# A change to a kernel

A Trainium2 kernel in raw Bass. Each change is traced through the code before it is run; then its result is given, and at the end why.

## The inputs

From the reference program:

~~~python
kernel_name = 'mk_adj_resnorm_d4_adj_r2_b6daa0'
~~~

The reference program's inputs, by name, type and shape:

~~~text
x: float32 [32, 256, 384]
adj: bool [32, 256, 256]
L0_gnn_W: float32 [12, 384, 32]
L0_gnn_b: float32 [32]
L0_gnn_w_src: float32 [12, 32, 1]
L0_gnn_w_dst: float32 [12, 32, 1]
L0_gnn_H_w: float32 [384, 384]
L0_gnn_H_b: float32 [384]
L1_gnn_Wq: float32 [384, 384]
L1_gnn_bq: float32 [384]
L1_gnn_Wk: float32 [384, 384]
L1_gnn_bk: float32 [384]
L1_gnn_Wv: float32 [384, 384]
L1_gnn_bv: float32 [384]
L1_gnn_Wf: float32 [384, 384]
L1_gnn_bf: float32 [384]
L2_gnn_Wq: float32 [384, 384]
L2_gnn_bq: float32 [384]
L2_gnn_Wk: float32 [384, 384]
L2_gnn_bk: float32 [384]
L2_gnn_Wv: float32 [384, 384]
L2_gnn_bv: float32 [384]
L2_gnn_Wf: float32 [384, 384]
L2_gnn_bf: float32 [384]
L3_gnn_Wq: float32 [384, 384]
L3_gnn_bq: float32 [384]
L3_gnn_Wk: float32 [384, 384]
L3_gnn_bk: float32 [384]
L3_gnn_Wv: float32 [384, 384]
L3_gnn_bv: float32 [384]
L3_gnn_Wf: float32 [384, 384]
L3_gnn_bf: float32 [384]
~~~

## The kernel

This version passes the check below. Parts that the changes do not touch are left out, as marked.

~~~python
import concourse.bass as bass
from concourse import mybir
from contextlib import ExitStack
F32 = mybir.dt.float32
F32R = mybir.dt.float32r
BF16 = mybir.dt.bfloat16
U8 = mybir.dt.uint8
ALU = mybir.AluOpType
ACT = mybir.ActivationFunctionType
P = 128
B, N, D = 32, 256, 384
NT = N // P
DC = D // P
HALVES = B // 2
EPS = 1e-5
GAT_HEADS, GAT_DIM = 12, 32
HEADS, HEAD_DIM = 6, 64
LAYERS = 3
NEG = -9000000000000000.0
MASKED_GAT = -1e30
BIG = 3e38
START = 4
def at(per_unit, half, u, n):
    return half * (2 * per_unit) + (u * per_unit + n + START)
def start(eng, *sems):
    for s in sems:
        eng.sem_inc(s, START)
def f32(ap):
    return ap.bitcast(F32)
def every_slot(eng, first, slot):
    last = first + (HALVES - 1)
    slot(None, (first, 0), None)
    slot((first, 0), (first, 1), None)
    with eng.Fori(0, HALVES - 1) as pair:
        half = first + pair
        slot((half, 1), (half + 1, 0), (half, 0))
        slot((half + 1, 0), (half + 1, 1), (half, 1))
    slot((last, 1), None, (last, 0))
    slot(None, None, (last, 1))
def behind(cur, prev, heads, j, lag):
    unit, h = (cur, j - lag) if j >= lag else (prev, j - lag + heads)
    return (*unit, h) if unit else None
def held(eng, sem, value, passed):
    eng.wait_ge(sem, value)
    eng.sem_inc(passed, 1)
def product(pe, out, a, b, first=True, last=True):
    pe.matmul(out, a[1], b[0], start=first, stop=False)
    pe.matmul(out, a[0], b[1], start=False, stop=False)
    return pe.matmul(out, a[0], b[0], start=False, stop=last)
def gat_phase(nc, x, adj, y, w, w_sd, b_row, hb_rows, ident_dram, sel_dram, fold_dram):
    STEPS = 9
    GROUPS = GAT_HEADS // 2
    with ExitStack() as ctx:
        def sb(name, shape, dt=F32):
            return ctx.enter_context(nc.sbuf_tensor("g_" + name, shape, dt))
        def sem(name):
            return ctx.enter_context(nc.semaphore("g_" + name))
        x_sb = [sb(f"x{p}", [P, NT, D]) for p in range(2)]
        adj_sb = [sb(f"adj{p}", [P, NT, N], U8) for p in range(2)]
        mask = [sb(f"mask{p}", [P, NT, N], BF16) for p in range(2)]
        w_stage = sb("w_stage", [P, 2, DC, D])
        w_hi, w_lo = sb("w_hi", [P, 2, DC, D], F32R), sb("w_lo", [P, 2, DC, D], F32R)
        sd_stage = sb("sd_stage", [P, DC, P])
        sd_hi, sd_lo = sb("sd_hi", [P, DC, P], F32R), sb("sd_lo", [P, DC, P], F32R)
        b_sb = sb("b", [P, D])
        hb_stage, hb_hi, hb = sb("hb_stage", [2 * 32, D]), sb("hb_hi", [2 * 32, D], F32R), sb("hb", [2 * 32, D], F32R)
        ones = sb("ones", [2 * 32, P], F32R)
        ident = sb("ident", [P, P])
        ident_bf = sb("ident_bf", [P, P], BF16)
        sel = sb("sel", [P, 2, GAT_HEADS])
        fold = sb("fold", [P, 2 * GAT_DIM])
        sel_dst = sb("sel_dst", [P, GAT_HEADS, P], F32R)
        sel_src = sb("sel_src", [P, GAT_HEADS, N], F32R)
        half_neg = sb("half_neg", [P, NT])
        xt_hi, xt_lo = sb("xt_hi", [P, DC, N], F32R), sb("xt_lo", [P, DC, N], F32R)
        th = sb("th", [P, NT, D])
        tt_hi, tt_lo = sb("tt_hi", [P, DC, N], F32R), sb("tt_lo", [P, DC, N], F32R)
        sd = [sb(f"sd{p}", [P, N], F32R) for p in range(2)]
        h_split = [sb(f"h_split{p}", [P, NT, GAT_HEADS, P], F32R) for p in range(2)]
        gate = [sb(f"gate{p}", [P, NT, D]) for p in range(2)]
        v_sb = sb("v", [P, 3, NT, N])
        exps = sb("exps", [P, 4, NT, N])
        nmax = sb("nmax", [P, 2, GAT_HEADS, NT])
        sums = sb("sums", [P, 2, GAT_HEADS, NT])
        recs = sb("recs", [P, 2, GAT_HEADS, NT])
        pt_hi, pt_lo = sb("pt_hi", [P, 3, NT, N], F32R), sb("pt_lo", [P, 3, NT, N], F32R)
        ct = [sb(f"ct{p}", [P, GROUPS, N]) for p in range(2)]
        cx = sb("cx", [P, NT, D])
        ce = sb("ce", [P, NT, D])
        residual = [sb(f"residual{p}", [P, NT, D]) for p in range(2)]
        mix = sb("mix", [P, NT, D])
        stats = sb("stats", [P, NT, 6])
        mv = sb("mv", [P, NT, 2])
        var = sb("var", [P, NT])
        rstd = sb("rstd", [P, NT])
        out_sb = [sb(f"out{p}", [P, NT, D]) for p in range(2)]
        z_ps = [ctx.enter_context(nc.psum_tensor(f"g_z{i}", [P, NT, N], F32)) for i in range(2)]
        pt_ps = [ctx.enter_context(nc.psum_tensor(f"g_pt{i}", [P, NT, N], F32)) for i in range(2)]
        cx_ps = [ctx.enter_context(nc.psum_tensor(f"g_cx{i}", [P, 512], F32)) for i in range(2)]
        pj_ps = [ctx.enter_context(nc.psum_tensor(f"g_pj{i}", [P, 512], F32)) for i in range(2)]
        passed = sem("passed")
        x_loaded = [sem(f"x_loaded{p}") for p in range(2)]
        stored = [sem(f"stored{p}") for p in range(2)]
        consts_loaded = sem("consts_loaded")
        consts_ready, zeros_ready, half_ready = sem("consts_ready"), sem("zeros_ready"), sem("half_ready")
        w_hi_done, w_split, hb_ready = sem("w_hi_done"), sem("w_split"), sem("hb_ready")
        mask_ready, x_share, x_used = sem("mask_ready"), sem("x_share"), sem("x_used")
        pj_made = sem("pj_made")
        pj_hi = sem("pj_hi")
        hi_copied = sem("hi_copied")
        pj_read = sem("pj_read")
        back_made, back_read = sem("back_made"), sem("back_read")
        scores, lrelu, maxed = sem("scores"), sem("lrelu"), sem("maxed")
        exped, inverted = sem("exped"), sem("inverted")
        transposed, pt_hi_done, pt_split = sem("transposed"), sem("pt_hi_done"), sem("pt_split")
        contexts, ctx_read, ctx_bias, ctx_min, ctx_exp, elu_done = (
            sem("contexts"), sem("ctx_read"), sem("ctx_bias"), sem("ctx_min"), sem("ctx_exp"), sem("elu_done"))
        gate_done = sem("gate_done")
        gated, summed, bn, aggr = sem("gated"), sem("summed"), sem("bn"), sem("aggr")
        var_eps, rstd_done, ln_done = sem("var_eps"), sem("rstd_done"), sem("ln_done")
        X, H, TT, G, SD, LAST = 0, 2, 4, 6, 7, 8
        ALL = tuple(range(DC))
        PE_PLAN = {0: [(X, ALL)], 1: [], 2: [(X + 1, ALL)], 3: [(H, (0, 1))], 4: [(H, (2,))], 5: [(H + 1, (0, 1))], 6: [(H + 1, (2,))],
                   7: [(TT, ALL)], 8: [(TT + 1, ALL)], 9: [(G, ALL)], 10: [(SD, ALL)], 11: [(LAST, ALL)]}
        PLAN = {j: k for j, made in PE_PLAN.items() for k, chunks in made if DC - 1 in chunks}
        BACK_PLAN = {4: 0, 5: 1}
        BANK = {X: 0, X + 1: 1, H: 0, H + 1: 0, TT: 1, TT + 1: 0, G: 1, SD: 0, LAST: 1}
        HI_STEPS = {H: 1, H + 1: 2, SD: 3}
        READ_STEPS = {X: 1, X + 1: 2, H: 3, H + 1: 4, TT: 5, TT + 1: 6, SD: 7}
        COPY_STEPS = {X: 1, X + 1: 2, TT: 3, TT + 1: 4}
        T_LAG, C_LAG = 2, 4
        def step(half, u, k):
            return at(STEPS, half, u, k)
        def reads(half, u, k):
            return at(len(READ_STEPS), half, u, READ_STEPS[k])
        def pj_bank(k):
            return pj_ps[BANK[k]]
        back_bank = pj_ps[1]
        block = ctx.enter_context(nc.Block())
        @block.sync
        def _(sp):
            def load(half, u):
                s = half * 2 + u
                sp.dma_start(x_sb[u][:, :, :], x[bass.ds(s, 1), :, :].rearrange("o (t p) d -> p (o t) d", p=P)).then_inc(x_loaded[u], 16)
                sp.dma_start(adj_sb[u][:, :, :], adj[bass.ds(s, 1), :, :].rearrange("o (t p) d -> p (o t) d", p=P)).then_inc(x_loaded[u], 16)
            def store(half, u):
                held(sp, ln_done, at(NT, half, u, NT), passed)
                sp.dma_start(y[bass.ds(half * 2 + u, 1), :, :].rearrange("o (t p) d -> p (o t) d", p=P), out_sb[u][:, :, :]).then_inc(stored[u], 16)
            start(sp, *stored)
            load(0, 0)
            for tile, source in ((ident, ident_dram), (sel, sel_dram), (fold, fold_dram), (w_stage, w), (sd_stage, w_sd), (hb_stage, hb_rows)):
                sp.dma_start(tile[:], source).then_inc(consts_loaded, 16)
            sp.dma_start(b_sb[:, :], b_row.partition_broadcast(P)).then_inc(consts_loaded, 16)
            load(0, 1)
            def load_again(half, u):
                held(sp, x_used, at(1, half, u, 1), passed)
                load(half + 1, u)
            load_again(0, 0)
            load_again(0, 1)
            store(0, 0)
            with sp.Fori(0, HALVES - 2) as i:
                load_again(i + 1, 0)
                store(i, 1)
                load_again(i + 1, 1)
                store(i + 1, 0)
            store(HALVES - 2, 1)
            store(HALVES - 1, 0)
            store(HALVES - 1, 1)
            for u in range(2):
                sp.wait_ge(stored[u], 16 * HALVES + START)
        @block.gpsimd
        def _(pool):
            start(pool, mask_ready, x_share, x_used, ctx_bias, summed, rstd_done, var_eps, ln_done)
            pool.memset(half_neg[:, :], -0.5).then_inc(half_ready, 1)
            for p in range(2):
                pool.memset(f32(h_split[p][:, :, :, :]), 0.0).then_inc(zeros_ready, 1)
            def make_mask(half, u, prev):
                if prev:
                    pool.wait_ge(scores, at(GAT_HEADS, *prev, GAT_HEADS))
                held(pool, x_loaded[u], half * 32 + 32, passed)
                pool.tensor_scalar(mask[u][:, :, :], adj_sb[u][:, :, :], -1.0, -MASKED_GAT, ALU.add, ALU.mult).then_inc(mask_ready, 1)
            def inverse_std(half, u, eps):
                held(pool, aggr, at(NT, half, u, NT), passed)
                pool.tensor_scalar(var[:, :], mv[:, :, 1], eps, None, ALU.add).then_inc(var_eps, 1)
                pool.wait_ge(var_eps, at(1, half, u, 1))
                pool.tensor_tensor(rstd[:, :], var[:, :], half_neg[:, :], ALU.pow).then_inc(rstd_done, 1)
            def add_bias(half, u):
                for t in range(NT):
                    pool.wait_ge(back_read, at(NT, half, u, t + 1))
                    last = pool.tensor_tensor(cx[:, t, :], cx[:, t, :], b_sb[:, :], ALU.add)
                last.then_inc(ctx_bias, 1)
            def total(half, u):
                held(pool, gated, at(1, half, u, 1), passed)
                pool.tensor_tensor(mix[:, :, :], mix[:, :, :], residual[u][:, :, :], ALU.add).then_inc(summed, 1)
            def share_of_x(half, u):
                pool.wait_ge(summed, at(1, half, u, -1))
                held(pool, gate_done, at(NT, half, u, NT), passed)
                pool.tensor_scalar(residual[u][:, :, :], gate[u][:, :, :], -1.0, 3.0, ALU.mult, ALU.add).then_inc(x_share, 1)
                pool.wait_ge(x_share, at(1, half, u, 1))
                pool.tensor_tensor(residual[u][:, :, :], residual[u][:, :, :], x_sb[u][:, :, :], ALU.mult).then_inc(x_used, 1)
            def layer_norm(half, u):
                pool.wait_ge(stored[u], half * 16 + START)
                held(pool, rstd_done, at(1, half, u, 1), passed)
                for t in range(NT):
                    pool.tensor_scalar(out_sb[u][:, t, :], mix[:, t, :], mv[:, t, 0:1], rstd[:, t:t + 1], ALU.subtract, ALU.mult).then_inc(ln_done, 1)
            def slot(cur, nxt, prev):
                for j in range(GAT_HEADS):
                    if nxt and j == 2:
                        make_mask(*nxt, prev)
                    if cur and j == 4:
                        share_of_x(*cur)
                    if prev and j == 6:
                        add_bias(*prev)
                    if prev and j == 9:
                        total(*prev)
                    if prev and j == 11:
                        inverse_std(*prev, 4 * EPS)
                        layer_norm(*prev)
            pool.wait_ge(half_ready, 1)
            every_slot(pool, 0, slot)
        def parts(u, t):
            g = h_split[u][:, t, :, :].rearrange("p (c b) n -> p c (b n)", b=2)
            firsts = (0, P + 2 * GAT_DIM)
            return [(g[:, :, f:f + GAT_DIM], g[:, :, f + GAT_DIM:f + 2 * GAT_DIM]) for f in firsts]
        @block.scalar
        def _(act):
# ... lines 227 to 250 left out
            def gate_tanh(half, u, k):
                t = 0 if k == G else 1
                act.wait_ge(x_used, at(1, half, u, -1))
                act.wait_ge(gated, at(1, half, u, -1))
                act.wait_ge(pj_made, step(half, u, k) + 1)
                act.activation(gate[u][:, t, :], pj_bank(k)[:, 0:D], ACT.Tanh, scale=0.5).then_inc(gate_done, 1)
            def slot(cur, nxt, prev):
                for j in range(GAT_HEADS):
                    if cur:
                        act.wait_ge(scores, at(GAT_HEADS, *cur, j + 1))
                        act.wait_ge(exped, at(GAT_HEADS, *cur, j - 2))
                        act.activation(v_sb[:, j % 3], z_ps[j % 2][:, :, :], ACT.Relu, scale=-0.8).then_inc(lrelu, 1)
                    if head := behind(cur, prev, GAT_HEADS, j, 1):
                        half, u, h = head
                        act.wait_ge(maxed, at(GAT_HEADS, half, u, h + 1))
                        act.wait_ge(transposed, at(GAT_HEADS, half, u, h - 3))
                        for t in range(NT):
                            last = act.activation(exps[:, h % 4, t, :], v_sb[:, h % 3, t, :], ACT.Exp, scale=-1.0,
                                                  bias=nmax[:, u, h, t:t + 1], accum_out=sums[:, u, h, t:t + 1])
                        last.then_inc(exped, 1)
                    if nxt and PLAN.get(j) in HI_STEPS:
                        hi_of_step(*nxt, PLAN[j], prev)
                    if head := behind(cur, prev, GAT_HEADS, j, T_LAG):
                        half, u, h = head
                        act.wait_ge(transposed, at(GAT_HEADS, half, u, h + 1))
                        act.wait_ge(contexts, at(GAT_HEADS, half, u, h - 2))
                        act.activation(pt_hi[:, h % 3], pt_ps[h % 2][:, :, :], ACT.Identity).then_inc(pt_hi_done, 1)
                    head = behind(cur, prev, GAT_HEADS, j, C_LAG)
                    if head and head[2] % 2 == 1:
                        half, u, h = head
                        c = h // 2
                        act.wait_ge(contexts, at(GAT_HEADS, half, u, h + 1))
                        act.activation(ct[u][:, c, :], cx_ps[c % 2][:, 0:N], ACT.Identity).then_inc(ctx_read, 1)
                    if prev and j == 8:
                        act.wait_ge(ctx_min, at(1, *prev, 1))
                        act.activation(ce[:, :, :], ce[:, :, :], ACT.Exp).then_inc(ctx_exp, 1)
                    if nxt and PLAN.get(j) in (G, LAST):
                        gate_tanh(*nxt, PLAN[j])
            every_slot(act, 0, slot)
        @block.vector
        def _(dve):
# ... lines 292 to 303 left out
            def lo_of_step(half, u, k):
                ps = pj_bank(k)
                if k in COPY_STEPS:
                    hi, lo, first = (xt_hi, xt_lo, X) if k < H else (tt_hi, tt_lo, TT)
                    cols = slice((k - first) * P, (k - first + 1) * P)
                    src = ps[:, 0:D].rearrange("p (c n) -> p c n", c=DC)
                    dve.wait_ge(pj_made, step(half, u, k) + 1)
                    dve.tensor_copy(hi[:, :, cols], src).then_inc(hi_copied, 1)
                    dve.wait_ge(hi_copied, at(len(COPY_STEPS), half, u, COPY_STEPS[k]))
                    dve.tensor_tensor(lo[:, :, cols], src, f32(hi[:, :, cols]), ALU.subtract).then_inc(pj_read, 1)
                    return
                dve.wait_ge(pj_hi, at(len(HI_STEPS), half, u, HI_STEPS[k]))
                if k in (H, H + 1):
                    src = ps[:, 0:D].rearrange("p (c b e) -> p c b e", b=2, e=GAT_DIM)
                    for b, (hi, lo) in enumerate(parts(u, k - H)):
                        last = dve.tensor_tensor(lo, src[:, :, b, :], f32(hi), ALU.subtract)
                    last.then_inc(pj_read, 1)
                elif k == SD:
                    for q in (1, 3):
                        rows = slice(32 * q, 32 * q + 32)
                        last = dve.tensor_tensor(sd[u][rows, :], ps[rows, 0:N], f32(sd[u][rows, :]), ALU.subtract)
                    last.then_inc(pj_read, 1)
            def invert(half, u):
                dve.wait_ge(exped, at(GAT_HEADS, half, u, GAT_HEADS))
                dve.reciprocal(recs[:, u, :, :], sums[:, u, :, :]).then_inc(inverted, 1)
            def divide(half, u, t):
                dve.wait_ge(inverted, at(1, half, u, 1))
                dve.wait_ge(back_made, at(NT, half, u, t + 1))
                dve.tensor_tensor(cx[:, t, :].rearrange("p (h e) -> p h e", e=GAT_DIM),
                                  back_bank[:, 0:D].rearrange("p (h e) -> p h e", e=GAT_DIM),
                                  recs[:, u, :, t].unsqueeze(2).to_broadcast([P, GAT_HEADS, GAT_DIM]), ALU.mult).then_inc(back_read, 1)
            def elu_argument(half, u):
                dve.wait_ge(ctx_bias, at(1, half, u, 1))
                dve.tensor_scalar(ce[:, :, :], cx[:, :, :], 0.0, None, ALU.min).then_inc(ctx_min, 1)
            def elu_and_gate(half, u):
                dve.wait_ge(ctx_exp, at(1, half, u, 1))
                dve.scalar_tensor_tensor(cx[:, :, :], ce[:, :, :], -1.0, cx[:, :, :], ALU.add, ALU.max).then_inc(elu_done, 1)
                dve.wait_ge(elu_done, at(1, half, u, 1))
                dve.wait_ge(ln_done, at(NT, half, u, 0))
                dve.scalar_tensor_tensor(mix[:, :, :], gate[u][:, :, :], 1.0, cx[:, :, :], ALU.add, ALU.mult).then_inc(gated, 1)
            def statistics(half, u):
                dve.wait_ge(summed, at(1, half, u, 1))
                for t in range(NT):
                    dve.bn_stats(stats[:, t, :], mix[:, t, :]).then_inc(bn, 1)
                for t in range(NT):
                    held(dve, bn, at(NT, half, u, t + 1), passed)
                    dve.bn_aggr(mv[:, t, :], stats[:, t, :]).then_inc(aggr, 1)
            def slot(cur, nxt, prev):
                for j in range(GAT_HEADS):
                    if cur:
                        held(dve, lrelu, at(GAT_HEADS, *cur, j + 1), passed)
                        for t in range(NT):
                            last = dve.tensor_tensor_reduce(
                                out=v_sb[:, j % 3, t, :], in0=z_ps[j % 2][:, t, :], in1=v_sb[:, j % 3, t, :], scale=-1.0,
                                scalar=BIG, op0=ALU.add, op1=ALU.min, accum_out=nmax[:, cur[1], j, t:t + 1])
                        last.then_inc(maxed, 1)
                    if prev and j - 1 in BACK_PLAN:
                        divide(*prev, BACK_PLAN[j - 1])
                    if prev and j == 9:
                        elu_and_gate(*prev)
                    if nxt and PLAN.get(j) in READ_STEPS:
                        lo_of_step(*nxt, PLAN[j])
                    if head := behind(cur, prev, GAT_HEADS, j, T_LAG):
                        half, u, h = head
                        dve.wait_ge(pt_hi_done, at(GAT_HEADS, half, u, h + 1))
                        dve.tensor_tensor(pt_lo[:, h % 3], pt_ps[h % 2][:, :, :], f32(pt_hi[:, h % 3]), ALU.subtract).then_inc(pt_split, 1)
                    if prev and j == 2:
                        invert(*prev)
                    if prev and j == 7:
                        elu_argument(*prev)
                    if prev and j == 11:
                        statistics(*prev)
            every_slot(dve, 0, slot)
        @block.tensor
        def _(pe):
            start(pe, pj_made, back_made, scores, transposed, contexts)
            def make_step(half, u, k, chunks):
# ... lines 381 to 396 left out
                elif k in (H, H + 1, G, LAST):
# ... lines 398 to 400 left out
                    for c in chunks:
                        last = product(pe, ps[:, 0:D], (xt_hi[:, c, rows], xt_lo[:, c, rows]), (w_hi[:, m, c, :], w_lo[:, m, c, :]),
                                       first=c == 0, last=m == 0 and c == DC - 1)
                    if m == 1 and DC - 1 in chunks:
                        last = pe.matmul(ps[:, 0:D], ones[:, :], hb[:, :], start=False, stop=True)
# ... lines 406 to 409 left out
                else:
                    for c in chunks:
                        last = product(pe, ps[:, 0:N], (sd_hi[:, c, :], sd_lo[:, c, :]), (tt_hi[:, c, :], tt_lo[:, c, :]),
                                       first=c == 0, last=c == DC - 1)
                if DC - 1 in chunks:
                    last.then_inc(pj_made, 1)
            def make_back(half, u, t, cur, nxt):
                if t == 0:
                    pe.wait_ge(ctx_read, at(GROUPS, half, u, GROUPS))
                    if nxt:
                        pe.wait_ge(pj_read, reads(*nxt, X + 1))
                    else:
                        pe.wait_ge(gate_done, at(NT, *(cur or (half, u)), NT))
                else:
                    pe.wait_ge(back_read, at(NT, half, u, t))
                for c in range(GROUPS):
                    last = pe.matmul(back_bank[:, c * 2 * GAT_DIM:(c + 1) * 2 * GAT_DIM], ct[u][:, c, t * P:(t + 1) * P], fold[:, :], start=True, stop=True)
                last.then_inc(back_made, 1)
            def slot(cur, nxt, prev):
                for j in range(GAT_HEADS):
                    if cur:
                        half, u = cur
                        if j == 0:
                            pe.wait_ge(pj_read, reads(half, u, SD))
                            pe.wait_ge(mask_ready, at(1, half, u, 1))
                        pe.wait_ge(maxed, at(GAT_HEADS, half, u, j - 1))
                        for t in range(NT):
                            z = z_ps[j % 2][:, t, :]
                            pe.matmul(z, sel_dst[:, j, :], sd[u][:, :], start=True, stop=False)
                            pe.matmul(z, sd[u][:, t * P:(t + 1) * P], sel_src[:, j, :], start=False, stop=False)
                            last = pe.matmul(z, ident_bf[:, :], mask[u][:, t, :], start=False, stop=True)
                        last.then_inc(scores, 1)
                    for k, chunks in PE_PLAN[j] if nxt else ():
                        make_step(*nxt, k, chunks)
                    if head := behind(cur, prev, GAT_HEADS, j, T_LAG):
                        half, u, h = head
                        pe.wait_ge(exped, at(GAT_HEADS, half, u, h + 1))
                        pe.wait_ge(pt_split, at(GAT_HEADS, half, u, h - 1))
                        for t in range(NT):
                            for kt in range(NT):
                                last = pe.transpose(pt_ps[h % 2][:, kt, t * P:(t + 1) * P], exps[:, h % 4, t, kt * P:(kt + 1) * P], ident[:, :])
                        last.then_inc(transposed, 1)
                    if head := behind(cur, prev, GAT_HEADS, j, C_LAG):
                        half, u, h = head
                        c = h // 2
                        pe.wait_ge(pt_split, at(GAT_HEADS, half, u, h + 1))
                        if h % 2 == 0:
                            pe.wait_ge(ctx_read, at(GROUPS, half, u, c - 1))
                        for kt in range(NT):
                            for part in (pt_lo, pt_hi):
                                last = pe.matmul(cx_ps[c % 2][:, 0:N], h_split[u][:, kt, h, :], part[:, h % 3, kt, :],
                                                 start=h % 2 == 0 and kt == 0 and part is pt_lo,
                                                 stop=h % 2 == 1 and kt == NT - 1 and part is pt_hi)
                        last.then_inc(contexts, 1)
                    if prev and j in BACK_PLAN:
                        make_back(*prev, BACK_PLAN[j], cur, nxt)
# ... lines 466 to 468 left out
            pe.wait_ge(hb_ready, 1)
            every_slot(pe, 0, slot)
def attention_phase(nc, y, adj, w, b_col, b_row, ident_dram):
    STEPS = 7
    Q, K, V, O = range(4)
    with ExitStack() as ctx:
        def sb(name, shape, dt=F32):
            return ctx.enter_context(nc.sbuf_tensor("a_" + name, shape, dt))
        def sem(name):
            return ctx.enter_context(nc.semaphore("a_" + name))
# ... lines 479 to 507 left out
        s_ps = [ctx.enter_context(nc.psum_tensor(f"a_s{i}", [P, NT, N], F32)) for i in range(2)]
        pt_ps = [ctx.enter_context(nc.psum_tensor(f"a_pt{i}", [P, NT, N], F32)) for i in range(2)]
        cx_ps = [ctx.enter_context(nc.psum_tensor(f"a_cx{i}", [P, 512], F32)) for i in range(2)]
        pj_ps = [ctx.enter_context(nc.psum_tensor(f"a_pj{i}", [P, 512], F32)) for i in range(2)]
# ... lines 512 to 516 left out
        w_hi_done, w_split, b_ready = sem("w_hi_done"), sem("w_split"), sem("b_ready")
        mask_ready, x_biased = sem("mask_ready"), sem("x_biased")
        pj_made = sem("pj_made")
        pj_hi = sem("pj_hi")
# ... lines 521 to 529 left out
        X, C, VS = 0, 2, 5
        HI_STEPS = VS
        BACK_AT = VS
        PLAN = {0: X, 2: C + 1, 3: C + 2, 5: VS + 1}
        LATE_PLAN = {0: X + 1, 1: C, 4: VS}
        BACK_PLAN, LATE_BACK_PLAN = {4: 1}, {3: 0}
        T_LAG, C_LAG = 2, 3
        W_DMAS = 3 * 16
        def step(half, u, k):
            return at(STEPS, half, u, k)
        def pj_bank(u, k):
            return pj_ps[(u + 1 + k) % 2]
        def back_bank(u, t):
            return pj_ps[(u + 1 + BACK_AT + t) % 2]
        def head_rows(h):
            return slice((h % 2) * HEAD_DIM, (h % 2 + 1) * HEAD_DIM)
        def samples(half, u):
            return y[bass.ds(half * 2 + u, 1), :, :].rearrange("o (t p) d -> p (o t) d", p=P)
        block = ctx.enter_context(nc.Block())
        def layers(eng, begin, slot):
            with eng.Fori(0, LAYERS) as layer:
                begin(layer)
                every_slot(eng, layer * HALVES, slot)
        @block.sync
        def _(sp):
            def load(pair, u):
                sp.dma_start(x_sb[u][:, :, :], samples(pair, u)).then_inc(x_loaded[u], 16)
                sp.dma_start(adj_sb[u][:, :, :], adj[bass.ds(pair * 2 + u, 1), :, :].rearrange("o (t p) d -> p (o t) d", p=P)).then_inc(x_loaded[u], 16)
            def load_weights(layer):
                sp.dma_start(w_stage[:, :, :, :], w[bass.ds(layer, 1), :, :].rearrange("o p n -> p (o n)").rearrange("p (m c n) -> p m c n", m=4, c=DC)).then_inc(w_loaded, 16)
                sp.dma_start(bc_stage[:, :, :], b_col[bass.ds(layer, 1), :, :].rearrange("o p n -> p (o n)").rearrange("p (m c) -> p m c", m=3)).then_inc(w_loaded, 16)
                sp.dma_start(br_stage[:, :], b_row[bass.ds(layer, 1), :].rearrange("o n -> (o n)").partition_broadcast(P)).then_inc(w_loaded, 16)
            def store(half, pair, u):
                held(sp, ln_done, at(NT, half, u, NT), passed)
                sp.dma_start(samples(pair, u), out_sb[u][:, :, :]).then_inc(stored[u], 16)
            def load_again(half, u, pair):
                held(sp, x_biased, at(1, half, u, 1), passed)
                load(pair, u)
            def layer_samples(layer, more):
                first = layer * HALVES
                for u in range(2):
                    load_again(first, u, 1)
                with sp.Fori(0, HALVES - 2) as pair:
                    for u in range(2):
                        load_again(first + pair + 1, u, pair + 2)
                        store(first + pair, pair, u)
                for u in range(2):
                    if more:
                        load_again(first + (HALVES - 1), u, 0)
                    store(first + (HALVES - 2), HALVES - 2, u)
                for u in range(2):
                    store(first + (HALVES - 1), HALVES - 1, u)
            start(sp, *stored)
            sp.dma_start(ident[:, :], ident_dram).then_inc(ident_loaded, 16)
            load(0, 0)
            load_weights(0)
            load(0, 1)
            with sp.Fori(0, LAYERS - 1) as layer:
                held(sp, w_split, layer * 4 + 4, passed)
                held(sp, b_ready, layer + 1, passed)
# ... lines 590 to 592 left out
            for u in range(2):
                sp.wait_ge(stored[u], 16 * HALVES * LAYERS + START)
        @block.gpsimd
        def _(pool):
            start(pool, mask_ready, x_biased, v_split, rstd_done, var_eps, ln_done)
            pool.memset(half_neg[:, :], -0.5).then_inc(half_ready, 1)
            for p in range(2):
                pool.memset(f32(v_hi[p][:, :, :, :]), 0.0).then_inc(zeros_ready, 1)
                pool.memset(f32(v_lo[p][:, :, :, :]), 0.0).then_inc(zeros_ready, 1)
            pool.wait_ge(half_ready, 1)
            pool.wait_ge(zeros_ready, 4)
            def make_mask(half, u, prev):
                if prev:
                    pool.wait_ge(maxed, at(HEADS, *prev, HEADS))
                held(pool, x_loaded[u], half * 32 + 32, passed)
                pool.tensor_scalar(mask[u][:, :, :], adj_sb[u][:, :, :], -1.0, -NEG * HEAD_DIM ** 0.5, ALU.add, ALU.mult).then_inc(mask_ready, 1)
            def add_output_bias(half, u):
                pool.wait_ge(pj_made, step(half, u, C))
                pool.wait_ge(back_read, at(NT, half, u, -NT))
                for t in range(NT):
                    last = pool.tensor_tensor(residual[u][:, t, :], x_sb[u][:, t, :], br[:, :], ALU.add)
                last.then_inc(x_biased, 1)
            def low_v(half, u, t):
                pool.wait_ge(v_hi_done, at(NT, half, u, t + 1))
                src = v[:, t, :].rearrange("p (h two d) -> p h two d", two=2, d=HEAD_DIM)
                for s in range(2):
                    hi, lo = (x[u][:, t, s::2, s * HEAD_DIM:(s + 1) * HEAD_DIM] for x in (v_hi, v_lo))
                    last = pool.tensor_tensor(lo, src[:, :, s, :], f32(hi), ALU.subtract)
                last.then_inc(v_split, 1)
            def inverse_std(half, u, eps):
                held(pool, aggr, at(NT, half, u, NT), passed)
                pool.tensor_scalar(var[:, :], mv[:, :, 1], eps, None, ALU.add).then_inc(var_eps, 1)
                pool.wait_ge(var_eps, at(1, half, u, 1))
                pool.tensor_tensor(rstd[:, :], var[:, :], half_neg[:, :], ALU.pow).then_inc(rstd_done, 1)
            def layer_norm(half, u):
                pool.wait_ge(stored[u], half * 16 + START)
                held(pool, rstd_done, at(1, half, u, 1), passed)
                for t in range(NT):
                    pool.tensor_scalar(out_sb[u][:, t, :], mix[:, t, :], mv[:, t, 0:1], rstd[:, t:t + 1], ALU.subtract, ALU.mult).then_inc(ln_done, 1)
            def begin(layer):
                pool.wait_ge(b_ready, layer + 1)
            def slot(cur, nxt, prev):
                for j in range(HEADS):
                    if nxt and j == 0:
                        make_mask(*nxt, prev)
                    if nxt and j == 5:
                        add_output_bias(*nxt)
                        for t in range(NT):
                            low_v(*nxt, t)
                    if prev and j == 4:
                        inverse_std(*prev, EPS)
                        layer_norm(*prev)
            layers(pool, begin, slot)
        @block.scalar
        def _(act):
            start(act, pj_hi, v_read, v_hi_done, exped, pt_hi_done, ct_hi_done)
            def hi_of_step(half, u, k):
                ps = pj_bank(u, k)
                if k >= VS:
                    t = k - VS
                    act.wait_ge(pj_made, step(half, u, k) + 1)
                    act.wait_ge(v_split, at(NT, half, u, 0))
                    act.activation(v[:, t, :], ps[:, 0:D], ACT.Identity).then_inc(v_read, 1)
                    act.wait_ge(v_read, at(NT, half, u, t + 1))
                    src = v[:, t, :].rearrange("p (h two d) -> p h two d", two=2, d=HEAD_DIM)
                    for s in range(2):
                        last = act.activation(v_hi[u][:, t, s::2, s * HEAD_DIM:(s + 1) * HEAD_DIM], src[:, :, s, :], ACT.Identity)
                    last.then_inc(v_hi_done, 1)
                    return
                act.wait_ge(pj_made, step(half, u, k) + 1)
                if k < C:
                    cols = slice((k - X) * P, (k - X + 1) * P)
                    act.activation(xt_hi[:, :, cols], ps[:, 0:D].rearrange("p (c n) -> p c n", c=DC), ACT.Identity).then_inc(pj_hi, 1)
                else:
                    c = k - C
                    for m in (Q, K):
                        last = act.activation(qk_hi[u][:, c, m, :], ps[:, m * N:(m + 1) * N], ACT.Identity, bias=bc[:, m, c:c + 1])
                    last.then_inc(pj_hi, 1)
            def begin(layer):
                act.wait_ge(w_loaded, layer * W_DMAS + W_DMAS)
                act.wait_ge(back_made, layer * (NT * B) + START)
                for m in range(4):
                    act.activation(w_hi[:, m], w_stage[:, m], ACT.Identity).then_inc(w_hi_done, 1)
                act.wait_ge(b_ready, layer + 1)
                act.wait_ge(zeros_ready, 4)
            def slot(cur, nxt, prev):
                for j in range(HEADS):
                    if nxt and j - 1 in LATE_PLAN:
                        hi_of_step(*nxt, LATE_PLAN[j - 1])
                    if head := behind(cur, prev, HEADS, j, 1):
                        half, u, h = head
                        i = (HEADS * u + h) % 4
                        act.wait_ge(maxed, at(HEADS, half, u, h + 1))
                        act.wait_ge(transposed, at(HEADS, half, u, h - 3))
                        for t in range(NT):
                            last = act.activation(probs[:, i, t, :], logits[:, h % 2, t, :], ACT.Exp, scale=-1.0,
                                                  bias=nmax[:, u, h, t:t + 1], accum_out=sums[:, u, h, t:t + 1])
                        last.then_inc(exped, 1)
                    if nxt and j in PLAN and PLAN[j] < VS:
                        hi_of_step(*nxt, PLAN[j])
                    if head := behind(cur, prev, HEADS, j, T_LAG):
                        half, u, h = head
                        act.wait_ge(transposed, at(HEADS, half, u, h + 1))
                        act.wait_ge(contexts, at(HEADS, half, u, h - 1))
                        act.activation(pt_hi[:, h % 2], pt_ps[h % 2][:, :, :], ACT.Identity).then_inc(pt_hi_done, 1)
                    head = behind(cur, prev, HEADS, j, C_LAG)
                    if head and head[2] % 2 == 1:
                        half, u, h = head
                        c = h // 2
                        act.wait_ge(contexts, at(HEADS, half, u, h + 1))
                        act.wait_ge(back_made, at(NT, half, u, 0))
                        act.activation(ct_hi[:, c, :], cx_ps[(3 * u + c) % 2][:, 0:N], ACT.Identity, bias=bc[:, V, c:c + 1]).then_inc(ct_hi_done, 1)
                    if nxt and j in PLAN and PLAN[j] >= VS:
                        hi_of_step(*nxt, PLAN[j])
            layers(act, begin, slot)
        @block.vector
        def _(dve):
            start(dve, pj_read, back_read, maxed, inverted, normed, pt_split, ct_split, bn, aggr)
            def lo_of_step(half, u, k):
                ps = pj_bank(u, k)
                dve.wait_ge(pj_hi, at(HI_STEPS, half, u, k + 1))
                if k < C:
                    cols = slice((k - X) * P, (k - X + 1) * P)
                    dve.tensor_tensor(xt_lo[:, :, cols], ps[:, 0:D].rearrange("p (c n) -> p c n", c=DC), f32(xt_hi[:, :, cols]), ALU.subtract).then_inc(pj_read, 1)
                else:
                    c = k - C
                    for m in (Q, K):
                        last = dve.scalar_tensor_tensor(qk_lo[u][:, c, m, :], ps[:, m * N:(m + 1) * N], bc[:, m, c:c + 1],
                                                        f32(qk_hi[u][:, c, m, :]), ALU.add, ALU.subtract)
                    last.then_inc(pj_read, 1)
            def normalise(half, u, h):
                dve.wait_ge(exped, at(HEADS, half, u, h + 1))
                dve.reciprocal(recs[:, u, h, :], sums[:, u, h, :]).then_inc(inverted, 1)
                dve.wait_ge(inverted, at(HEADS, half, u, h + 1))
                for t in range(NT):
                    last = dve.tensor_scalar(probs[:, (HEADS * u + h) % 4, t, :], probs[:, (HEADS * u + h) % 4, t, :], recs[:, u, h, t:t + 1], None, ALU.mult)
                last.then_inc(normed, 1)
            def begin(layer):
                dve.wait_ge(w_loaded, layer * W_DMAS + W_DMAS)
                dve.wait_ge(x_biased, layer * B + START)
                dve.wait_ge(ct_hi_done, layer * (DC * B) + START)
                dve.wait_ge(ct_split, layer * (DC * B) + START)
                dve.tensor_copy(bc[:, :, :], bc_stage[:, :, :])
                dve.tensor_copy(br[:, :], br_stage[:, :]).then_inc(b_ready, 1)
                dve.wait_ge(b_ready, layer + 1)
                for m in range(4):
                    dve.wait_ge(w_hi_done, layer * 4 + m + 1)
                    dve.tensor_tensor(w_lo[:, m], w_stage[:, m], f32(w_hi[:, m]), ALU.subtract).then_inc(w_split, 1)
            def add_back(half, u, t):
                dve.wait_ge(x_biased, at(1, half, u, 1))
                dve.wait_ge(ln_done, at(NT, half, u, 0))
                dve.wait_ge(back_made, at(NT, half, u, t + 1))
                dve.tensor_tensor(mix[:, t, :], back_bank(u, t)[:, 0:D], residual[u][:, t, :], ALU.add).then_inc(back_read, 1)
            def statistics(half, u):
                for t in range(NT):
                    dve.wait_ge(back_read, at(NT, half, u, t + 1))
                    dve.bn_stats(stats[:, t, :], mix[:, t, :]).then_inc(bn, 1)
                for t in range(NT):
                    held(dve, bn, at(NT, half, u, t + 1), passed)
                    dve.bn_aggr(mv[:, t, :], stats[:, t, :]).then_inc(aggr, 1)
            def slot(cur, nxt, prev):
                for j in range(HEADS):
                    if nxt and LATE_PLAN.get(j - 1) == X + 1:
                        lo_of_step(*nxt, X + 1)
                    if cur:
                        half, u = cur
                        if j == 0:
                            dve.wait_ge(mask_ready, at(1, half, u, 1))
                        dve.wait_ge(scores, at(HEADS, half, u, j + 1))
                        held(dve, exped, at(HEADS, half, u, j - 1), passed)
                        for t in range(NT):
                            last = dve.tensor_tensor_reduce(
                                out=logits[:, j % 2, t, :], in0=s_ps[j % 2][:, t, :], in1=mask[u][:, t, :], scale=-HEAD_DIM ** -0.5,
                                scalar=BIG, op0=ALU.add, op1=ALU.min, accum_out=nmax[:, u, j, t:t + 1])
                        last.then_inc(maxed, 1)
                    if nxt and LATE_PLAN.get(j - 1) == C:
                        lo_of_step(*nxt, LATE_PLAN[j - 1])
                    if prev and j - 1 in LATE_BACK_PLAN:
                        add_back(*prev, LATE_BACK_PLAN[j - 1])
                    if head := behind(cur, prev, HEADS, j, 1):
                        normalise(*head)
                    if nxt and PLAN.get(j, VS) < VS:
                        lo_of_step(*nxt, PLAN[j])
                    if prev and j in BACK_PLAN:
                        add_back(*prev, BACK_PLAN[j])
                    if head := behind(cur, prev, HEADS, j, T_LAG):
                        half, u, h = head
                        dve.wait_ge(pt_hi_done, at(HEADS, half, u, h + 1))
                        dve.tensor_tensor(pt_lo[:, h % 2], pt_ps[h % 2][:, :, :], f32(pt_hi[:, h % 2]), ALU.subtract).then_inc(pt_split, 1)
                    head = behind(cur, prev, HEADS, j, C_LAG)
                    if head and head[2] % 2 == 1:
                        half, u, h = head
                        c = h // 2
                        dve.wait_ge(ct_hi_done, at(DC, half, u, c + 1))
                        dve.scalar_tensor_tensor(ct_lo[:, c, :], cx_ps[(3 * u + c) % 2][:, 0:N], bc[:, V, c:c + 1],
                                                 f32(ct_hi[:, c, :]), ALU.add, ALU.subtract).then_inc(ct_split, 1)
                    if prev and j == 4:
                        statistics(*prev)
            layers(dve, begin, slot)
        @block.tensor
        def _(pe):
            def make_step(half, u, k):
                ps = pj_bank(u, k)
                if k in (X, X + 1):
                    pe.wait_ge(v_read, at(NT, half, u, k - X - 1))
                elif k < VS:
                    pe.wait_ge(pj_read, at(HI_STEPS, half, u, k if k == C else k - 1))
                else:
                    pe.wait_ge(pj_read, at(HI_STEPS, half, u, k - 1))
                    pe.wait_ge(back_read, at(NT, half, u, k - BACK_AT - 3))
                if k < C:
                    t = k - X
                    pe.wait_ge(x_loaded[u], half * 32 + 32)
                    for c in range(DC):
                        last = pe.transpose(ps[:, c * P:(c + 1) * P], x_sb[u][:, t, c * P:(c + 1) * P], ident[:, :])
                elif k < VS:
                    cols = slice((k - C) * P, (k - C + 1) * P)
                    for m in (Q, K):
                        for c in range(DC):
                            last = product(pe, ps[:, m * N:(m + 1) * N], (w_hi[:, m, c, cols], w_lo[:, m, c, cols]), (xt_hi[:, c, :], xt_lo[:, c, :]),
                                           first=c == 0, last=c == DC - 1)
                else:
                    rows = slice((k - VS) * P, (k - VS + 1) * P)
                    for c in range(DC):
                        last = product(pe, ps[:, 0:D], (xt_hi[:, c, rows], xt_lo[:, c, rows]), (w_hi[:, V, c, :], w_lo[:, V, c, :]),
                                       first=c == 0, last=c == DC - 1)
                last.then_inc(pj_made, 1)
            def make_back(half, u, t, cur, nxt):
                if t == 0:
                    pe.wait_ge(ct_split, at(DC, half, u, DC))
                if nxt:
                    pe.wait_ge(pj_read, at(HI_STEPS, *nxt, BACK_AT - 1 + t))
                else:
                    pe.wait_ge(v_read, at(NT, *(cur or (half, u)), NT))
                    pe.wait_ge(back_read, at(NT, half, u, 0))
                rows = slice(t * P, (t + 1) * P)
                for c in range(DC):
                    last = product(pe, back_bank(u, t)[:, 0:D], (ct_hi[:, c, rows], ct_lo[:, c, rows]), (w_hi[:, O, c, :], w_lo[:, O, c, :]),
                                   first=c == 0, last=c == DC - 1)
                last.then_inc(back_made, 1)
            def begin(layer):
                pe.wait_ge(w_split, layer * 4 + 4)
                pe.wait_ge(back_read, layer * (NT * B) + START)
            def slot(cur, nxt, prev):
                for j in range(HEADS):
                    if cur:
                        half, u = cur
                        if j == 0:
                            pe.wait_ge(pj_read, at(HI_STEPS, half, u, HI_STEPS))
                        pe.wait_ge(maxed, at(HEADS, half, u, j - 1))
                        c, rows = j // 2, head_rows(j)
                        for t in range(NT):
                            nodes = slice(t * P, (t + 1) * P)
                            last = product(pe, s_ps[j % 2][:, t, :], (qk_hi[u][rows, c, Q, nodes], qk_lo[u][rows, c, Q, nodes]),
                                           (qk_hi[u][rows, c, K, :], qk_lo[u][rows, c, K, :]))
                        last.then_inc(scores, 1)
                    if nxt and j in PLAN:
                        make_step(*nxt, PLAN[j])
                    if prev and j in BACK_PLAN:
                        make_back(*prev, BACK_PLAN[j], cur, nxt)
                    if head := behind(cur, prev, HEADS, j, T_LAG):
                        half, u, h = head
                        i = (HEADS * u + h) % 4
                        pe.wait_ge(normed, at(HEADS, half, u, h + 1))
                        pe.wait_ge(pt_split, at(HEADS, half, u, h - 1))
                        for t in range(NT):
                            for kt in range(NT):
                                last = pe.transpose(pt_ps[h % 2][:, kt, t * P:(t + 1) * P], probs[:, i, t, kt * P:(kt + 1) * P], ident[:, :])
                        last.then_inc(transposed, 1)
                    if head := behind(cur, prev, HEADS, j, C_LAG):
                        half, u, h = head
                        c = h // 2
                        pe.wait_ge(pt_split, at(HEADS, half, u, h + 1))
                        if h == 0:
                            pe.wait_ge(v_split, at(NT, half, u, NT))
                        if h % 2 == 0:
                            pe.wait_ge(ct_split, at(DC, half, u, c - 1))
                        for kt in range(NT):
                            last = product(pe, cx_ps[(3 * u + c) % 2][:, 0:N], (v_hi[u][:, kt, h, :], v_lo[u][:, kt, h, :]),
                                           (pt_hi[:, h % 2, kt, :], pt_lo[:, h % 2, kt, :]),
                                           first=h % 2 == 0 and kt == 0, last=h % 2 == 1 and kt == NT - 1)
                        last.then_inc(contexts, 1)
                    if nxt and j in LATE_PLAN:
                        make_step(*nxt, LATE_PLAN[j])
                    if prev and j in LATE_BACK_PLAN:
                        make_back(*prev, LATE_BACK_PLAN[j], cur, nxt)
            start(pe, pj_made, back_made, scores, transposed, contexts)
            pe.wait_ge(ident_loaded, 16)
            layers(pe, begin, slot)
def build(nc, x, adj, gat_w, gat_sd, gat_b, gat_hb, att_w, att_b_col, att_b_row, ident, sel, fold, y):
    gat_phase(nc, x, adj, y, gat_w, gat_sd, gat_b, gat_hb, ident, sel, fold)
    attention_phase(nc, y, adj, att_w, att_b_col, att_b_row, ident)
def kernel(**inputs):
    import numpy as np
    import concourse.bacc as bacc
    from concourse.bass_utils import run_bass_kernel_spmd
    a = {name: np.asarray(value) for name, value in inputs.items()}
    def rows_in(mats):
        return np.ascontiguousarray(np.stack([m.reshape(DC, P, -1) for m in mats]).transpose(2, 0, 1, 3))
    w_heads = a["L0_gnn_W"].transpose(1, 0, 2).reshape(D, D)
    w_sd = np.zeros((D, P), np.float32)
    for h in range(GAT_HEADS):
        rows = slice(h * GAT_DIM, (h + 1) * GAT_DIM)
        for q, name in enumerate(("L0_gnn_w_dst", "L0_gnn_w_dst", "L0_gnn_w_src", "L0_gnn_w_src")):
            w_sd[rows, 32 * q + h] = a[name][h, :, 0]
    sel = np.zeros((P, 2, GAT_HEADS), np.float32)
    for h in range(GAT_HEADS):
        for q in range(4):
            sel[32 * q + h, q // 2, h] = 1.0
    names = [f"L{layer}_gnn_" for layer in range(1, LAYERS + 1)]
    arrays = {
        "x": np.ascontiguousarray(a["x"]),
        "adj": np.ascontiguousarray(a["adj"]),
        "gat_w": rows_in([w_heads, a["L0_gnn_H_w"].T]),
        "gat_sd": rows_in([w_sd])[:, 0],
        "gat_b": np.tile(a["L0_gnn_b"], GAT_HEADS),
        "gat_hb": np.concatenate([np.tile(np.concatenate([a["L0_gnn_H_b"][None], np.zeros((31, D), np.float32)]), (2, 1))]),
        "att_w": np.stack([rows_in([a[n + m] for m in ("Wq", "Wk", "Wv", "Wf")]).reshape(P, -1) for n in names]),
        "att_b_col": np.stack([rows_in([a[n + m].reshape(D, 1) for m in ("bq", "bk", "bv")]).reshape(P, -1) for n in names]),
        "att_b_row": np.stack([a[n + "bf"] for n in names]),
        "ident": np.eye(P, dtype=np.float32),
        "sel": sel,
        "fold": np.kron(np.eye(2), np.tile(np.eye(GAT_DIM), (2, 1))).astype(np.float32),
    }
    arrays = {n: np.ascontiguousarray(v) for n, v in arrays.items()}
    nc = bacc.Bacc("TRN2", target_bir_lowering=False, num_devices=1)
    drams = [nc.dram_tensor(n, v.shape, mybir.dt.from_np(v.dtype), kind="ExternalInput").ap() for n, v in arrays.items()]
    y = nc.dram_tensor("y", (B, N, D), F32, kind="ExternalOutput").ap()
    build(nc, *drams, y)
    return run_bass_kernel_spmd(nc, [arrays], core_ids=[0]).results[0]["y"]
~~~

## The check

Each version is built for the chip and then run in the instruction-level simulator with its race detector on. The run must end, and the outputs must be finite and agree with the reference within bounds. A version can fail by a data race, a semaphore race, a deadlock, NaN or inf, wrong values, a read of memory that it has not written, or a refusal by the build. The simulator fills memory that was never written with NaN and refuses most reads of bytes that still belong to an earlier tile. The race detector takes semaphore waits and drains, with what follows from them, as order. Queue order serves between TensorE's matmuls and transposes, except in the row-tile case below; on another engine it does not order a compute instruction's write after an earlier compute instruction's read, whatever the distance. It also counts as data races, when nothing orders them, two engines on one PSUM bank and 32-partition quadrant, reads included; two matmuls from different row tiles of one tiling mode into one bank and quadrant; and two Pool instructions in which different Q7 cores both read or both write the same 16 partitions, the cores being counted from each operand's start partition. A wait on an engine's compute instruction covers its earlier compute instructions. Most reads of SBUF or PSUM bytes last written under another tensor's name are refused, padding included.

## Change 1, to the kernel above

~~~diff
--- before.py
+++ after.py
@@ -756,8 +756,6 @@
                         lo_of_step(*nxt, X + 1)
                     if cur:
                         half, u = cur
-                        if j == 0:
-                            dve.wait_ge(mask_ready, at(1, half, u, 1))
                         dve.wait_ge(scores, at(HEADS, half, u, j + 1))
                         held(dve, exped, at(HEADS, half, u, j - 1), passed)
                         for t in range(NT):
~~~

### Trace

1. One hunk, in the attention phase's vector `slot`. It removes `if j == 0: dve.wait_ge(mask_ready, at(1, half, u, 1))`. Touched: semaphore `mask_ready`, and the order between the Pool write of SBUF `mask[u]` and its VectorE read. No shape, bank, operand or index changes.

2. Writer and reader. Pool's `make_mask(*nxt, prev)` runs at j == 0 and writes `mask[u][:, :, :]` by `tensor_scalar(...).then_inc(mask_ready, 1)`. VectorE reads `in1=mask[u][:, t, :]` in `tensor_tensor_reduce` at every j of the slot where that unit is `cur`. Number the slots s, with cur = s, nxt = s+1, prev = s-1: mask(s+1) is written in Pool's slot s and first read in VectorE's slot s+1, j = 0.

3. Counts. `at(1, half, u, 1)` is 2·half + u + 5. Unit (0,0) needed 5 (START 4 plus one mask), (0,1) needed 6, (7,1) needed 20, and the last unit of layer 2 (half 47, u 1) needed 100. In the printed attention streams the deleted line is the only wait on `mask_ready`; the gat phase has its own semaphore and waits in PE.

4. Does the remaining `dve.wait_ge(scores, at(HEADS, half, u, j + 1))` bring the mask in? `scores` comes from PE. At j == 0 PE waits for `pj_read, at(HI_STEPS, half, u, HI_STEPS)`, which VectorE increments, and for `maxed`, also VectorE's. The score products read only `qk_hi` and `qk_lo`. Here, unlike in the gat phase, PE adds no mask and waits for none. This path does not close it.

5. Does a wait on a later Pool instruction cover the mask, as a wait covers earlier instructions of that engine? After mask(s+1), Pool issues `var_eps`, `rstd_done` and `ln_done` of s-1 at j == 4, then `x_biased` and `v_split` of s+1 at j == 5. Each needs its waiters listed.
   `ln_done`(s-1): VectorE's `add_back` for unit s waits for it through `at(NT, half, u, 0)`, but `LATE_BACK_PLAN` {3: 0} places that in slot s+1 at j = 4, after the reads at j = 0.
   `v_split`(s+1): PE waits for it at `h == 0` with C_LAG 3, so in slot s+1 at j = 3. ACT's VS steps in slot s wait only for `at(NT, half, u, 0)`, the previous units; the wait reaching unit s+1 occurs in slot s+1 at j = 5.
   `x_biased`(s+1): SP's `load_again` waits for it and reloads the same parity, which serves unit s+3. VectorE's own wait is in `add_back`(s+1), slot s+2.
   None brings order to VectorE before the first read.

6. First trip. Unit (0,0): Pool passes `half_ready`, `zeros_ready`, then `held(pool, x_loaded[u], 32)` and writes mask[0]. VectorE's `begin(0)` waits for `w_loaded` 48, and for START values of `x_biased`, `ct_hi_done` and `ct_split`, all met without any mask. ACT's `zeros_ready` 4 covers memsets that precede the mask. `x_loaded` reaches PE too, but it orders the input DMA, not Pool's computation. The read stays unordered.

7. Middle and last trips. For unit (7,1) the list of step 5 is the same. At the last unit, slot (last, 1) has `nxt` None, so no new Pool work for a successor enters, and its mask was written one slot earlier with the same later signals. A layer boundary adds `x_biased, layer * B + START`, which covers the previous layer's units only.

8. Could engine independence be masked by timing? Projections and weight splits take long, so the mask likely lands first and values would likely be right. The Trainium skill's overview says engines run in parallel and synchronise only through semaphores, so elapsed time gives no order, and the detector takes only waits and drains.

9. Other direction: does Pool overwrite a mask still being read? `pool.wait_ge(maxed, at(HEADS, *prev, HEADS))` covers unit s-1, which shares parity with s+1, so that closes. `half, u = cur` remains and is used; no name is lost. `mask_ready` increments without waiters cause no blocking or semaphore race.

10. Partly left out: `hi_of_step` and `make_step` of the gat phase, and three SP lines; the attention engine streams that decide are printed. The single fault is Pool's write of `mask[u]` against VectorE's first reads of it, from j = 0 on, unordered on every schedule. It needs no bad timing to be reported. The forecast is a data race, ahead of stale values, which would need a slow Pool.

Verdict before the run: it fails with a data race (chance of passing: 4 in 100).

### Result

The version failed with a data race.

~~~text
RaceCondition: Single-core race (core 0)
READ(a_mask0) without proper synchronization with prior op WRITE(a_mask0) which is Pool instruction #334, but this READ is only synchronized with Pool instructions through #333.
Prior Instruction I-3436 :  PL TensorScalarPtr out=[dt.float32@a_mask0_set:[[512, 128], [1, 512]]] in=[dt.uint8@a_adj0_set:[[512, 128], [1, 512]], -1, 72000000000000000] op0=AluOpType.add reverse0=False op1=AluOpType.mult reverse1=False apply_transpose=False is_tensor_scalar_addr=False is_scalar_tensor_tensor=False is_tensor_tensor_scan=False negate_second_output=False  update:S[a_mask_ready]++1
Current Instruction I-4252 : DVE TENSOR_TENSOR_REDUCE_ADD_MIN out=[dt.float32@a_logits_set:[[1024, 128], [1, 256]], dt.float32@a_nmax_set:[[24, 128], [1, 1]]] in=[dt.float32@a_s0_set:[[512, 128], [1, 256]], dt.float32@a_mask0_set:[[512, 128], [1, 256]], 300000000000000000000000000000000000000, -0.125] isa_opcode=174 verify=True op_name=TENSOR_TENSOR_REDUCE_ADD_MIN rd1_en=True subdim=0 shape=CustomDveShape.TTSS imm2=0.0 row=1 perf_max=0 stateful=False 
~~~

## Trying a fix

Steps 4 and 10 found it: the prior op is the Pool write of `a_mask0`, #334, by I-3436; the current op is VectorE's read, I-4252, ordered only through Pool #333. PE must wait for `mask_ready` before `scores`, as the gat phase does, keeping VectorE's deletion.

~~~diff
--- before.py
+++ after.py
@@ -838,4 +838,5 @@
                         if j == 0:
                             pe.wait_ge(pj_read, at(HI_STEPS, half, u, HI_STEPS))
+                            pe.wait_ge(mask_ready, at(1, half, u, 1))
                         pe.wait_ge(maxed, at(HEADS, half, u, j - 1))
                         c, rows = j // 2, head_rows(j)
~~~

PE now waits for the unit's mask before its first score product, and VectorE's kept `scores` wait carries that order to the read at j == 0. Pool makes the mask one slot earlier and needs `maxed` only from two units back, so no cycle closes. The count `at(1, half, u, 1)` is the deleted one, and Pool's later increments remain ordered behind those counted. No memory is added; a hidden second fault is unlikely. Chance of passing: 96 in 100.

The patched version passed the check.

The pass confirms the race gone in the simulator; the patched version was not run on a chip. The patch cures the fault and keeps VectorE's deletion, moving the wait into the PE stream. It orders more than needed: the score products, which read no mask, and the PE work behind them can no longer run ahead of a late mask. A wait in VectorE before its first read would order less, but would undo the change.

## Why change 1 failed

A wait orders a reader behind a compute instruction's write only if at least one increment that it must count follows that write through completed instructions, waits or drains. This comes from the check's rule on waits and drains; the Trainium skill's architecture overview likewise calls unsynchronised access by parallel engines a real hazard, so a chip is exposed too. Before the change, one VectorE wait per unit at j == 0 protected these reads for all later heads.

The trace in hindsight. The forecast was right. Steps 4 and 5 decided it and hold: `scores` brought no mask order with it, and no later Pool signal brought order to VectorE before the reads at j = 0. The patched version changes what step 4 examined, so that `scores` now carries that order.

The counts 5, 6, 20, 100 and 48 hold on a recount. Step 9 leaves out the start of a layer, where `prev` is None and no `maxed` wait runs; from the second layer on, `held(pool, aggr, ...)` in the preceding layer's last slot already puts Pool behind VectorE's earlier mask reads. Step 10's list of left-out parts is incomplete: declarations of the attention phase, that of `mask` among them, and further gat lines are left out too. The engine streams on which steps 4 and 5 rest are printed, and the message names the buffer `a_mask0`. For the check, the result settles step 8's doubt: simulated time gives no order.

To carry over. When a wait on a producer's semaphore is removed, follow each remaining wait before the first read back to its increments, and check whether any of them is ordered at or after the producer's write; a wait on another engine does not count unless the increment it counts is itself ordered after that write, directly or through further waits.
